# A change to a kernel

A Trainium2 kernel in Tile. Each change is traced through the code before it is run; then its result is given, and at the end why.

## The inputs

The reference program's inputs, by name, type and shape:

~~~text
L0_attn_x: float32 [2, 1024, 128]
L0_attn_ln_scale: float32 [128]
L0_attn_ln_bias: float32 [128]
L0_attn_wq: float32 [128, 128]
L0_attn_wk: float32 [128, 128]
L0_attn_wv: float32 [128, 128]
L0_ffn_gate_W: float32 [128, 8]
L0_ffn_W1: float32 [8, 128, 64]
L0_ffn_b1: float32 [8, 64]
L0_ffn_W2: float32 [8, 64, 128]
L0_ffn_b2: float32 [8, 128]
L0_ffn_Ws1: float32 [128, 64]
L0_ffn_bs1: float32 [64]
L0_ffn_Ws2: float32 [64, 128]
L0_ffn_bs2: float32 [128]
L0_ffn_route_scale: float32 []
L1_attn_Wq: float32 [128, 1024]
L1_attn_Wk: float32 [128, 512]
L1_attn_Wv: float32 [128, 512]
L1_attn_Wo: float32 [1024, 128]
L1_ffn_scale: float32 [128]
L1_ffn_gate_w: float32 [16, 128]
L1_ffn_gate_b: float32 [16]
L1_ffn_mlp1_w: float32 [16, 256, 128]
L1_ffn_mlp1_b: float32 [16, 256]
L1_ffn_mlp2_w: float32 [16, 128, 128]
L1_ffn_mlp2_b: float32 [16, 128]
~~~

## The kernel

This version passes the check below. Parts that the changes do not touch are left out, as marked.

~~~python
import math
from collections import Counter, defaultdict
from itertools import islice
from contextlib import ExitStack
import concourse.bass as bass
import concourse.tile as tile
from concourse import mybir
from concourse.masks import make_identity
F32 = mybir.dt.float32
F32R = mybir.dt.float32r
I32 = mybir.dt.int32
AF = mybir.ActivationFunctionType
ALU = mybir.AluOpType
AX = mybir.AxisListType
PE = mybir.EngineType.PE
PSUM = bass.MemoryType.PSUM
DRAM = bass.MemoryType.DRAM
D = 128
B = 2
T = 1024
NCHUNK = 4
CH = 512
TPC = 4
ORDER = """
# ... lines 25 to 28 left out
APART = (3, 4, 6, 7, 12, 14, 15, 18, 21, 22, 24, 26, 27, 28, 29, 30, 31)
INV_SQRT_D = 1.0 / float(D) ** 0.5
def cols(t, w=128):
    return slice(t * w, (t + 1) * w)
def run(*gens):
    for g in gens:
        for _ in g:
            pass
class Side:
    def __init__(self, net=None):
        self.q = []
        self.net = net
    def add(self, gen):
        self.q.append(gen)
    def step(self, n=1):
        while n > 0 and self.q:
            with ExitStack() as ctx:
                if self.net is not None:
                    for ins in self.net.marks.values():
                        ctx.enter_context(self.net.tc.issue_after(ins.ins))
                if next(self.q[0], self) is self:
                    self.q.pop(0)
                else:
                    n -= 1
    def drain(self):
        while self.q:
            self.step()
class Net:
    def __init__(self, tc, aps):
        self.tc = tc
        self.nc = tc.nc
        self.a = aps
    def pool(self, ctx, name, bufs=1, space=None, side=None):
        kw = {} if space is None else {"space": space}
        if space is not DRAM:
            kw["reuse_waits"] = "tile"
        if side is not None:
            kw["side"] = side
        return ctx.enter_context(self.tc.tile_pool(name=name, bufs=bufs, **kw))
    def setup(self, ctx):
# ... lines 69 to 71 left out
        self.nx = Counter()
        self.psu = None
        self.early = True
        self.const = self.pool(ctx, "const")
        self.small = self.pool(ctx, "small", 4)
# ... lines 77 to 81 left out
        self.x = [self.const.tile([128, TPC, D], F32, name=f"x_{c}") for c in range(NCHUNK)]
# ... lines 83 to 86 left out
        self.ident = self.const.tile([128, 128], F32, name="ident")
        make_identity(nc, self.ident)
        ones = self.tok.tile([128, CH], F32, tag="xT", name="ones")
        nc.vector.memset(ones, 1.0)
        self.ones_r = self.const.tile([128, 128], F32R, name="ones_r")
        nc.vector.tensor_copy(self.ones_r, ones[:, 0:128])
        self.ones = ones
    def pt(self, shape, name):
        return self.pst.tile(shape, F32, tag="t", name=name)
    def rsqrt(self, v, n, name):
        nc = self.nc
        y = self.small.tile([128, n], F32, tag="rsy", name=f"rs_{name}")
        w = self.small.tile([128, n], F32, tag="rsw", name=f"rw_{name}")
        nc.vector.tensor_single_scalar(w.bitcast(I32), v.bitcast(I32), 1, ALU.logical_shift_right)
        nc.vector.tensor_scalar(y.bitcast(I32), w.bitcast(I32), -1.0, float(0x5F3759DF), ALU.mult, ALU.add)
        for _ in range(3):
            nc.vector.tensor_mul(w, y, y)
            nc.vector.scalar_tensor_tensor(w, w, -0.5, v, ALU.mult, ALU.mult)
            nc.vector.scalar_tensor_tensor(y, w, 1.5, y, ALU.add, ALU.mult)
        return y
    def stats(self, srcs, name):
        nc = self.nc
        n = len(srcs)
        st = self.small.tile([128, n, nc.vector.BN_STATS_DIM], F32, tag="bnst", name=f"bs_{name}")
        mv = self.small.tile([128, n, 2], F32, tag="bnmv", name=f"mv_{name}")
        for i, src in enumerate(srcs):
            nc.vector.bn_stats(st[:, i, :], src)
            nc.vector.bn_aggr(mv[:, i, :], st[:, i, :])
            if i % 2 == 1:
                yield
        return mv
    def layer_norm(self, dsts, srcs, name, mul=1.0, eps=1e-5):
# ... lines 119 to 121 left out
        v = self.small.tile([128, n], F32, tag="rsv", name=f"rv_{name}")
# ... lines 123 to 125 left out
        for i in range(n):
# ... lines 127 to 129 left out
            if i % 2 == 1:
                yield
    def split(self, dst, src, lo=None):
        nc = self.nc
        nc.scalar.copy(dst[0], src)
        (lo or nc.vector).tensor_sub(dst[1], src, dst[0].bitcast(F32))
    def mm3(self, out, lhs, rhs, start=True, stop=True):
        for i, (l, r) in enumerate(((0, 0), (0, 1), (1, 0))):
            self.nc.tensor.matmul(out, lhsT=lhs[l], rhs=rhs[r], start=start and i == 0, stop=stop and i == 2)
    def transposes(self, dst, src):
        for t in range(TPC):
            self.nc.tensor.transpose(dst[:, cols(t)], src[:, t, :], self.ident)
    def attn0(self, ctx, cb, side_plan):
        nc, a = self.nc, self.a
        NG = 4
        wp = self.pool(ctx, "a0w")
        self.hot_r = wp.tile([128, CH], F32R, name="hot_r")
        nc.vector.tensor_copy(self.hot_r, self.ones)
        big = [self.pool(cb, "a0b0", side="right"), self.pool(ctx, "a0b1")]
        wk = self.pool(ctx, "a0wk", 2)
        ptp = self.pool(ctx, "a0pt", 8)
        ps_s = self.ps_s = self.pool(ctx, "a0s", 2, PSUM)
        def weight(name):
            return [wp.tile([128, 128], F32, name=name)] + [
                wp.tile([128, 128], F32R, name=f"{name}{i}") for i in range(2)
            ]
        wq, wk_, wq0, wk0 = (weight(x) for x in ("wq", "wk", "wq0s", "wk0s"))
        wv = wp.tile([128, 128], F32, name="wv")
        lnT = wp.tile([128, 2], F32, name="lnT")
        hm = wp.tile([128, 5], F32, name="hmask")
        mexp = [wp.tile([128, TPC, 128], F32R, name=f"mexp{i}") for i in range(2)]
        id_r = [wp.tile([128, 128], F32R, name=f"id_r{i}") for i in range(2)]
        lnsb = wp.tile([128, 2, D], F32, name="lnsb")
# ... lines 163 to 173 left out
        KS = [big[b].tile([128, NG, T], F32R, name=f"KS_{b}") for b in range(B)]
        V = [[big[b].tile([128, 4, 16, 32], F32, name=f"V_{b}_{i}") for i in range(2)] for b in range(B)]
        scratch = {}
        for k, c in [(0, 0), (1, 0), (1, 1), (0, 1), (1, 2), (1, 3), (0, 2), (0, 3)]:
            scratch[c, k] = self.dram.tile([NG, 4, 32, CH], F32, tag="a0d", name=f"{'qk'[k]}d_{c}", bufs=8)
        for c, k in list(scratch)[:3]:
            nc.sync.dma_start(out=scratch[c, k][:, :, 24:32, :], in_=self.hot_r.bitcast(F32))
        for x in mexp:
            nc.gpsimd.tensor_scalar_mul(x, self.ones.rearrange("p (t r) -> p t r", t=TPC), 0.0)
        nc.gpsimd.tensor_copy(id_r[0], self.ident)
        nc.gpsimd.tensor_scalar_mul(id_r[1], self.ident, hm[:, 4:5])
        self.load_x(2)
        self.load_x(3)
# ... lines 187 to 194 left out
        def prep_ln(cs, act=()):
# ... lines 196 to 198 left out
            v = self.small.tile([128, n], F32, tag="rsv", name=f"rv_a0_{cs[0]}")
            nc.vector.tensor_scalar(v, mv[:, :, 1], 1.000001, 1e-11, ALU.mult, ALU.add)
            rs = self.rsqrt(v, n, f"a0_{cs[0]}")
            if act:
                nm = self.small.tile([128, n], F32, tag="rsn", name=f"rn_a0_{cs[0]}")
                nc.vector.scalar_tensor_tensor(nm, mv[:, :, 0], -1.0, rs, ALU.mult, ALU.mult)
            yield
            for i, c in enumerate(cs):
                xn = xns[c] = self.tok.tile([128, TPC, D], F32, tag="xn", name=f"xn0_{c}")
                for t in range(TPC):
                    k = i * TPC + t
                    if c in act:
                        nc.scalar.activation(
                            xn[:, t, :], src[k], AF.Identity, bias=nm[:, k : k + 1], scale=rs[:, k : k + 1]
                        )
                    else:
                        nc.vector.tensor_scalar(
                            xn[:, t, :], src[k], mv[:, k, 0:1], rs[:, k : k + 1], ALU.subtract, ALU.mult
# ... lines 217 to 219 left out
        def prep_x0(c):
            tp = self.pt([128, CH], f"tp0_{c}")
            self.transposes(tp, xns[c])
            xT = self.tok.tile([128, CH], F32, tag="xT", name=f"xT0_{c}")
            xh = [self.hl.tile([128, CH], F32R, tag=f"fh{k}", name=f"xT{k}_{c}", bufs=3) for k in range(2)]
            nc.scalar.activation(xh[0], tp, AF.Identity, bias=lnT[:, 1:2], scale=lnT[:, 0:1])
            nc.vector.tensor_scalar(xT, tp, lnT[:, 0:1], lnT[:, 1:2], ALU.mult, ALU.add)
            nc.vector.tensor_sub(xh[1], xT, xh[0].bitcast(F32))
            xTs[c] = (xT, xh)
            yield
        def prep_x(c, dve=False):
            tp = self.pt([128, CH], f"tp0_{c}")
            self.transposes(tp, xns[c])
            xT = self.tok.tile([128, CH], F32, tag="xT", name=f"xT0_{c}")
            if dve:
                nc.vector.tensor_scalar(xT, tp, lnT[:, 0:1], lnT[:, 1:2], ALU.mult, ALU.add)
            else:
                nc.scalar.activation(xT, tp, AF.Identity, bias=lnT[:, 1:2], scale=lnT[:, 0:1])
            yield
            xh = [self.hl.tile([128, CH], F32R, tag=f"fh{k}", name=f"xT{k}_{c}", bufs=3) for k in range(2)]
# ... lines 240 to 242 left out
        def prep_q(c):
            p = self.pt([128, CH], f"pq_{c}")
            self.mm3(p, wq[1:], xTs[c][1])
            hl = [wk.tile([128, CH], F32R, tag=f"hl{k}", name=f"q{k}_{c}") for k in range(2)]
            self.split(hl, p)
            store(hl, (0, 0, 1), c, 0)
            if c < 2:
                qload(c)
            yield
        def qload(c):
            if c > 0:
                QM[c] = wk.tile([128, NG, CH], F32R, tag="QM", name=f"QM_{c}")
            bands(QM[c], scratch[c, 0], 0 if c else 1)
        def banded(dst, w, c, k):
            p = self.pt([128, CH], f"pb{k}_{c}")
            self.mm3(p, w[1:], xTs[c][1])
            t = wk.tile([128, CH], F32R, tag="bt", name=f"bt{k}_{c}")
            nc.scalar.activation(t, p, AF.Identity, bias=hm[:, 2 * k + 1 : 2 * k + 2], scale=hm[:, 2 * k : 2 * k + 1])
            nc.vector.tensor_sub(dst, p, t.bitcast(F32))
        def store(hl, order, c, k):
            d = scratch[c, k]
            for i, w in enumerate(order):
                nc.sync.dma_start(out=d[:, :, 8 * i : 8 * i + 8, :], in_=hl[w].bitcast(F32))
            return d
        def bands(dst, d, g0):
            nc.sync.dma_start(out=dst[:, g0:].bitcast(F32), in_=d[g0:].rearrange("g j r t -> (j r) g t"))
        def prep_k(c):
            p = self.pt([128, CH], f"pk_{c}")
            self.mm3(p, wk_[1:], xTs[c][1])
            hl = [wk.tile([128, CH], F32R, tag=f"hl{k}", name=f"k{k}_{c}") for k in range(2)]
            self.split(hl, p)
            bands(KS[c // 2][:, :, cols(c % 2, CH)], store(hl, (0, 1, 0), c, 1), 1 if c < 2 else 0)
            yield
        def prep_v(c):
            xT = xTs[c][0]
            p = self.pt([128, CH], f"pv_{c}")
            for t in range(TPC):
                nc.tensor.matmul(p[:, cols(t)], lhsT=xT[:, cols(t)], rhs=wv, start=True, stop=True)
            (nc.scalar.copy if c < 2 else nc.vector.tensor_copy)(
                V[c // 2][c % 2][:, :, :, 0:8], p.rearrange("p (t h d) -> p t h d", t=4, h=16)
            )
            yield
        def prep_res(c):
            xn = xns[c]
            nc.gpsimd.tensor_mul(xn, xn, lnsb[:, 0:1, :].to_broadcast([128, TPC, D]))
            nc.gpsimd.tensor_add(xn, xn, lnsb[:, 1:2, :].to_broadcast([128, TPC, D]))
            nc.gpsimd.tensor_add(self.x[c], self.x[c], xn)
            yield
        def prep(cs):
            yield from prep_ln(cs)
            for c in cs:
                yield from prep_x(c)
            for c in cs:
                yield from prep_k(c)
            for c in cs:
                yield from prep_q(c)
            for c in cs:
                yield from prep_v(c)
                yield from prep_res(c)
        QM = {}
        mxs = {}
        sts = []
        QX = {}
        def s_unit(n, t, h, pr):
            c, g = groups[n]
            if n not in mxs:
                mxs[n] = self.small.tile([128, 2, 4, TPC], F32, tag="mx", name=f"mx_{n}", bufs=3)
            ps = ps_s.tile([128, 2, CH], F32, tag="s", name=f"s_{n}_{t}_{h}_{pr}")
            for k in range(2):
                r = slice(32 * (2 * pr + k), 32 * (2 * pr + k) + 24)
                with ExitStack() as ctx:
                    if len(sts) > 5:
                        ctx.enter_context(self.tc.issue_after(sts[-5].ins))
                    self.last_s = nc.tensor.matmul(
                        ps[:, k, :], lhsT=QM[c][r, g, cols(t)], rhs=KS[c // 2][r, g, cols(h, CH)], start=True, stop=True
                    )
                if k == 0:
                    yield
            self.marks["V"] = nc.vector.tensor_reduce(
                mxs[n][:, h, 2 * pr : 2 * pr + 2, t : t + 1], ps, AX.X, ALU.max, negate=True
            )
        def dense(ps, k):
            for _ in range(k):
                nc.tensor.matmul(ps, lhsT=self.ones_r, rhs=self.hot_r, start=True, stop=True)
        def s_finish(n):
            m = mxs.pop(n)
            x = mexp[n % 2]
            nc.vector.tensor_tensor(
                x.rearrange("p t (j r) -> p j t r", j=4)[:, :, :, 24], m[:, 0], m[:, 1], ALU.min
            )
            def row():
                c, g = groups[n]
                ps = self.pt([128, CH], f"qx_{n}")
                nc.tensor.matmul(ps, lhsT=id_r[1], rhs=QM[c][:, g, :], start=True, stop=False)
                for t in range(TPC):
                    nc.tensor.matmul(ps[:, cols(t)], lhsT=x[:, t, :], rhs=id_r[0], start=False, stop=t == 3)
                QX[n] = wk.tile([128, CH], F32R, tag="QX", name=f"QX_{n}", bufs=3)
                nc.scalar.copy(QX[n], ps)
            due[now[0] + 4].append(row)
        pairs = [None, None]
        sts.clear()
        def st_unit(n, kt, j, wide=False):
            c, g = groups[n]
            if j % 2 == 0:
                pairs[0] = ptp.tile([128, 2, CH], F32, tag="pt", name=f"pt_{n}_{kt}_{j}")
                pairs[1] = ps_s.tile([128, 2, CH], F32, tag="s", name=f"stw_{n}_{kt}_{j}") if wide else None
            e = pairs[0][:, j % 2, :]
            w = pairs[1]
            ps = self.pt([128, CH], f"st_{n}_{kt}_{j}") if w is None else w[:, j % 2, :]
            sts.append(
                nc.tensor.matmul(
                    ps, lhsT=KS[c // 2][32 * j : 32 * j + 25, g, cols(kt)], rhs=QX[n][32 * j : 32 * j + 25, :],
                    start=True, stop=True,
                )
            )
            if w is None:
                self.marks["A"] = nc.scalar.activation(e, ps, AF.Exp, scale=INV_SQRT_D)
            elif j % 2 == 1:
                self.marks["A"] = nc.scalar.activation(pairs[0], w, AF.Exp, scale=INV_SQRT_D)
            return e
        avs = {}
        def av_half(n, kt, i, es):
            c, g = groups[n]
            if (kt, i) == (0, 0):
                avs[n] = self.psy.tile([128, CH], F32, tag="y", name=f"av_{n}")
            q = cols(i, 256)
            def av(j):
                return nc.tensor.matmul(
                    avs[n][cols(j, 32), q], lhsT=V[c // 2][kt // 4][:, kt % 4, 4 * g + j, :], rhs=es[j][:, q],
                    start=kt == 0 and i == 0, stop=kt == 7 and i == 1, tile_position=(0, 32 * j),
                )
            if (kt, i) == (0, 0):
                dense(avs[n], BURST)
            first = av(3)
            with self.tc.issue_after(first.ins):
                for j in (2, 1, 0):
                    av(j)
        def av_finish(n):
            o = wk.tile([128, CH], F32, tag="avs", name=f"avs_{n}", bufs=1)
            nc.scalar.copy(o, avs.pop(n))
            due[now[0] + 5].append(lambda: av_add(n, o))
        def av_add(n, o):
            c, g = groups[n]
            tp = self.pt([128, CH], f"avt_{n}")
            for t in range(TPC):
                nc.tensor.transpose(tp[:, cols(t)], o[:, cols(t)], self.ident)
            tv = tp.rearrange("p (t h e) -> p t h e", t=4, h=4)
            rz = self.small.tile([128, TPC, 4], F32, tag="rz", name=f"rz_{n}")
            nc.vector.reciprocal(rz, tv[:, :, :, 8])
            ov = self.small.tile([128, TPC, 4, 8], F32, tag="ov", name=f"ov_{n}", bufs=2)
# ... lines 393 to 395 left out
                )
            self.nx[("a0", c)] += 1
            xs = self.x[c][:, :, cols(g, 32)]
            nc.gpsimd.tensor_add(xs, xs, ov.rearrange("p t h e -> p t (h e)"))
        groups = [(c, g) for c in range(NCHUNK) for g in range(NG)]
        s_stream = [(n, t, h, pr) for n in range(16) for t in range(TPC) for h in range(2) for pr in range(2)]
        t_stream = [(n, kt, j) for n in range(16) for kt in range(8) for j in range(4)]
        LEAD = 19
        W0 = 22
        BURST = 5
        NW = 6
        AVLAG = 4
        hot = self.psy.tile([128, CH], F32, tag="y", name="hot")
        for _ in range(W0):
            nc.tensor.matmul(hot, lhsT=self.ones_r, rhs=self.hot_r, start=True, stop=True)
        run(prep_ln((0, 1), act=(1,)))
        run(prep_x(0), prep_x(1, True))
        QM[0] = wk.tile([128, NG, CH], F32R, tag="QM", name="QM_0")
        banded(QM[0][:, 0, :], wq0, 0, 0)
        for c in range(2):
            banded(KS[0][:, 0, cols(c, CH)], wk0, c, 1)
        side = Side(self)
        for g in (prep_k(0), prep_k(1), prep_q(0), prep_v(0), prep_v(1)):
            side.add(g)
        def warm(k):
            with self.tc.issue_after(self.last_s.ins):
                dense(hot, k)
        def s_gen():
            for n, t, h, pr in s_stream:
                yield from s_unit(n, t, h, pr)
                if (t, h, pr) == (3, 1, 1):
                    s_finish(n)
                yield
        sg = s_gen()
        now = [0]
        due = defaultdict(list)
        def tick():
            for f in due.pop(now[0], ()):
                f()
            now[0] += 1
        at = defaultdict(list)
        for n in range(16):
            for i in range(16):
                at[32 * n + 3 + AVLAG + (2 * i + 2 if i < 8 else 2 * i)].append((n, i // 2, i % 2))
        with self.tc.manual_schedule(engines={PE}):
            for u in range(2 * LEAD):
                next(sg)
                if u % 4 == 3 or u == 1:
                    warm(3 if side.q else NW)
                    side.step()
                tick()
            side.drain()
            for g in (prep_q(1), prep_res(0), prep_res(1)):
                side.add(g)
            es = {}
            over = False
            plan = {16: lambda: prep((2, 3))}
            plan.update(side_plan)
            u = 0
            while at or due:
                if over and u % 4 == 0:
                    dense(self.pt([128, CH], f"hot_{u}"), 1)
                if u in (136, 264):
                    qload(u // 128 + 1)
                if u in plan:
                    side.add(plan[u]())
                if u % (4 if u < 160 else 10 if u < 300 else 6) == 2:
                    if side.q:
                        side.step()
                        if not over and (u >= 160 or 16 < u < 54):
                            dense(self.pt([128, CH], f"hot_{u}"), 2)
                if u == 160:
                    assert not side.q
                if u < 9 and u % 2 == 0:
                    warm(2)
                if u < len(t_stream):
                    es[t_stream[u]] = st_unit(*t_stream[u], over)
                over = next(sg, True) is True
                if over and u % 4 == 1:
                    at[u + 2] = at.pop(u, []) + at.pop(u + 2, [])
                for n, kt, i in at.pop(u, ()):
                    av_half(n, kt, i, [es[n, kt, j] for j in range(4)])
                    if (kt, i) == (7, 1):
                        due[now[0] + 1].append(lambda n=n: av_finish(n))
                        if n == 7:
                            cb.close()
                tick()
                u += 1
            side.drain()
    def topk(self, sc, k, E, name):
# ... lines 486 to 488 left out
        s1 = self.small.tile([128, n, 1], F32, tag="tk1", name=f"tk1_{name}")
        eq = self.small.tile([128, n, E], F32, tag="tk2", name=f"tk2_{name}")
        work = self.small.tile([128, n, E], F32, tag="tk3", name=f"tk3_{name}")
        sel = self.small.tile([128, n, E], F32, tag="tk4", name=f"tk4_{name}")
        first = self.small.tile([128, n, 1], F32, tag="tk5", name=f"tk5_{name}")
        for i in range(k):
            cur = sc if i == 0 else work
            m = first if i == 0 else s1
            nc.vector.tensor_reduce(m, cur, AX.X, ALU.max)
            nc.vector.tensor_tensor(eq, cur, m.to_broadcast([128, n, E]), ALU.is_equal)
# ... lines 499 to 503 left out
            if i == 0:
                nc.vector.tensor_copy(sel, eq)
            else:
                nc.vector.tensor_add(sel, sel, eq)
            yield
        return sel, first
    def normalise(self, w, E, name):
        nc = self.nc
        n = w.shape[1]
        s = self.small.tile([128, n, 1], F32, tag="nrm", name=f"nrm_{name}")
        nc.vector.tensor_reduce(s, w[:, :, 0:E], AX.X, ALU.add)
        nc.vector.reciprocal(s, s)
        nc.vector.tensor_mul(w[:, :, 0:E], w[:, :, 0:E], s.to_broadcast([128, n, E]))
    def ffn0_weights(self):
# ... lines 518 to 520 left out
        self.f0gw = wp.tile([128, 8], F32, name="f0gw")
        self.f0w1 = [wp.tile([128, 576], F32, name="f0w1")] + [wp.tile([128, 576], F32R, name=f"f0w1{i}") for i in range(2)]
        self.f0b1 = wp.tile([128, 5], F32, name="f0b1")
        self.f0w2 = wp.tile([128, 5, 128], F32, name="f0w2")
        self.f0b2 = wp.tile([9, 128], F32, name="f0b2")
        self.f0rs = wp.tile([128, 1], F32, name="f0rs")
        self.idx = self.const.tile([128, 16], F32, name="idx")
# ... lines 528 to 536 left out
    def ffn0_front(self, c):
        nc = self.nc
        E = 8
        assert self.nx[("a0", c)] == 4
        xl = self.tok.tile([128, TPC, D], F32, tag="xn", name=f"f0xl_{c}")
# ... lines 542 to 544 left out
        def pt(shape, name):
            if self.psu is not None:
                return self.psu.tile(shape, F32, tag="v", name=name, bufs=1)
            return self.pt(shape, name)
        tp = pt([128, CH], f"f0tp_{c}")
        self.transposes(tp, xl)
        xT = self.tok.tile([128, CH], F32, tag="xT", name=f"f0T_{c}")
        nc.scalar.copy(xT, tp)
        yield
        xh = [self.hl.tile([128, CH], F32R, tag=f"fh{k}", name=f"f0x{k}_{c}", bufs=3) for k in range(2)]
# ... lines 555 to 557 left out
        for t in range(TPC):
            nc.tensor.matmul(lg[:, t, :], lhsT=xT[:, cols(t)], rhs=self.f0gw, start=True, stop=True)
        sc = self.small.tile([128, TPC, E], F32, tag="f0sc", name=f"f0sc_{c}")
        nc.scalar.activation(sc, lg, AF.Exp, scale=-1.0)
        nc.vector.tensor_scalar(sc, sc, 1.0, None, ALU.add)
        nc.vector.reciprocal(sc, sc)
        nc.vector.tensor_scalar(sc, sc, self.f0rs, None, ALU.mult)
        yield
        sel, _ = yield from self.topk(sc, 2, E, f"f0_{c}")
        g = self.small.tile([128, TPC, E + 1], F32, tag="f0g", name=f"f0g_{c}")
# ... lines 568 to 573 left out
        gT = self.hl.tile([E + 1, CH], F32, tag="fgT", name=f"f0gT_{c}", bufs=3)
        nc.scalar.copy(gT, gp)
        gd = self.dram.tile([E, CH], F32, tag="f0gd", name=f"f0gd_{c}", bufs=4)
        nc.sync.dma_start(out=gd, in_=gT[0:E])
        self.f0st[c] = (xh, gT, gd)
        yield
    def ffn0_up(self, c):
        nc, wk = self.nc, self.f0k
        xh, gT, gd = self.f0st[c]
        gb = [wk.tile([128, CH], F32, tag="f0gb", name=f"f0gb_{c}_{f}", bufs=4) for f in range(4)]
        for e in range(8):
            nc.sync.dma_start(
                out=gb[e // 2][cols(e % 2, 64), :], in_=gd[e : e + 1, :].to_broadcast([64, CH])
            )
        hs = []
        for f in (4, 0, 1, 2, 3):
            m = 128 if f < 4 else 64
            if self.psu is None:
                p = self.pt([128, CH], f"f0p_{c}_{f}")
            else:
                p = self.psu.tile([128, CH], F32, tag="u", name=f"f0p_{c}_{f}", bufs=3)
            self.mm3(p[:m], [w[:, 128 * f : 128 * f + m] for w in self.f0w1[1:]], xh)
            h = wk.tile([128, CH], F32, tag="f0h", name=f"f0h_{c}_{f}", bufs=8)
            nc.scalar.activation(h[:m], p[:m], AF.Gelu, bias=self.f0b1[:m, f : f + 1])
            if f < 4:
                (nc.gpsimd if f in (0, 2) else nc.vector).tensor_mul(h, h, gb[f])
            hs.append((h, m, f))
            if self.early:
                yield
        self.f0st[c] = (gT, hs)
        yield
    def ffn0_down(self, c):
        nc = self.nc
        gT, hs = self.f0st.pop(c)
        whole = self.early
        if whole:
            y = self.psy.tile([128, TPC, D], F32, tag="y", name=f"f0y_{c}")
        for t in range(TPC):
            yt = y[:, t, :] if whole else self.pt([128, D], f"f0y_{c}_{t}")
            nc.tensor.matmul(yt, lhsT=gT[:, cols(t)], rhs=self.f0b2, start=True, stop=False)
            for h, m, f in hs:
                nc.tensor.matmul(yt, lhsT=h[:m, cols(t)], rhs=self.f0w2[:m, f, :], start=False, stop=(f == 3))
            if not whole:
                xt = self.x[c][:, t, :]
# ... lines 618 to 624 left out
    def attn1_weights(self, ctx):
# ... lines 626 to 628 left out
        self.cos = wp.tile([128, T], F32, name="cos")
        self.sin = wp.tile([128, T], F32, name="sin")
        self.cmask = wp.tile([128, 128], F32, name="cmask")
        self.bmask = wp.tile([4, 4, 1], F32, name="bmask")
        self.a1wq = [wp.tile([128, 1024], F32R, name=f"a1wq{i}") for i in range(2)]
        self.a1wk = [wp.tile([128, 512], F32R, name=f"a1wk{i}") for i in range(2)]
        self.a1wvo = [wp.tile([128, 4, 256], F32R, name=f"a1wvo{i}") for i in range(2)]
        for ws, nm, i in ((self.a1wk, "a1wk", 0), (self.a1wq, "a1wq", 0), (self.a1wq, "a1wq", 1)):
            raw = self.tok.tile([128, CH], F32, tag="xT", name=f"r_{nm}{i}")
            ld(out=raw, in_=a[nm][:, cols(i, CH)])
            yield
            self.split([w[:, cols(i, CH)] for w in ws], raw, nc.gpsimd)
            yield
        for kv in range(4):
            raw = self.tok.tile([128, CH], F32, tag="xT", name=f"r_wvo{kv}")
# ... lines 644 to 646 left out
            p = self.pt([128, 256], f"wvo_{kv}")
            nc.tensor.matmul(p, lhsT=raw[:, 0:128], rhs=raw[:, 128:384], start=True, stop=True)
            self.split([w[:, kv, :] for w in self.a1wvo], p)
            yield
# ... lines 651 to 655 left out
    def attn1_pools(self, ctx):
        self.a1x = self.pool(ctx, "a1x", 1, side="right")
        self.a1p = self.pool(ctx, "a1p", 2, side="right")
        self.a1r = self.pool(ctx, "a1r", 2, side="right")
        self.a1k = self.pool(ctx, "a1wkp", 2, side="right")
    def attn1_x(self, b):
        return [self.a1x.tile([128, 2, CH], F32R, tag=f"a1xT{k}", name=f"a1xT{k}_{b}") for k in range(2)]
    def attn1_front(self, b, xh, i):
# ... lines 664 to 666 left out
        xl = self.tok.tile([128, TPC, D], F32, tag="xn", name=f"a1xl_{c}")
# ... lines 668 to 675 left out
    def rope(self, dst, p, i, name):
        nc, wk = self.nc, self.a1r
        cs = cols(i, CH)
        A = wk.tile([128, CH], F32, tag="rA", name=f"rA_{name}", bufs=2)
        Bt = wk.tile([128, CH], F32, tag="rB", name=f"rB_{name}")
        nc.vector.tensor_mul(A, p, self.cos[:, cs])
        nc.vector.tensor_mul(Bt[0:64], p[64:128], self.sin[64:128, cs])
        nc.vector.tensor_mul(Bt[64:128], p[0:64], self.sin[0:64, cs])
        nc.gpsimd.tensor_add(A, A, Bt)
        nc.scalar.copy(dst[0], A)
        nc.gpsimd.tensor_sub(dst[1], A, dst[0].bitcast(F32))
    def attn1_proj(self, b, kv, xh):
        nc, pp = self.nc, self.a1p
        K = [pp.tile([128, T], F32R, tag=f"K{k}", name=f"K{k}_{b}_{kv}") for k in range(2)]
        Q = [pp.tile([128, 2, T], F32R, tag=f"Q{k}", name=f"Q{k}_{b}_{kv}") for k in range(2)]
        V = pp.tile([128, 8, 2, 129], F32, tag="V", name=f"V_{b}_{kv}")
        def gen():
            nc.gpsimd.memset(V[:, :, :, 128:129], 1.0)
            for i in range(2):
                assert (b, i) in self.fronts
                xi = [w[:, i, :] for w in xh]
                p = self.pt([128, CH], f"kp_{b}_{kv}_{i}")
                self.mm3(p, [w[:, cols(kv)] for w in self.a1wk], xi)
                self.rope([w[:, cols(i, CH)] for w in K], p, i, f"k_{b}_{kv}_{i}")
                yield
                for h in range(2):
                    hh = 2 * kv + h
                    p = self.pt([128, CH], f"qp_{b}_{hh}_{i}")
                    self.mm3(p, [w[:, cols(hh)] for w in self.a1wq], xi)
                    self.rope([w[:, h, cols(i, CH)] for w in Q], p, i, f"q_{b}_{hh}_{i}")
                    yield
                for j in range(2):
                    p = self.pt([128, 2, 256], f"vp_{b}_{kv}_{i}_{j}")
                    for u in range(2):
                        self.mm3(
                            p[:, u, :], [w[:, i, cols(2 * j + u)] for w in xh], [w[:, kv, :] for w in self.a1wvo]
                        )
                    k0 = 4 * i + 2 * j
                    nc.scalar.copy(V[:, k0 : k0 + 2, :, 0:128], p.rearrange("p u (h d) -> p u h d", h=2))
                    yield
        return (K, Q, V), gen()
    def rows_apart(self, b, kv, qc):
        return 16 * b + 4 * kv + qc in APART
    def attn1_s(self, kvt, b, kv, qc, res):
        nc, wk = self.nc, self.a1k
        K, Q, V = kvt
        m = self.small.tile([128, 4], F32, tag="a1m", name=f"m_{b}_{kv}_{qc}")
        for t in range(2):
            qt = 2 * qc + t
            n = (qt + 1) * 128
            for h in range(2):
                col = m[:, 2 * h + t : 2 * h + t + 1]
                ini = -3.0e38
                for k0 in range(0, n, CH):
                    k1 = min(n, k0 + CH)
                    s = self.a1s.tile([128, CH], F32, tag="s", name=f"s_{b}_{kv}_{h}_{qt}_{k0}")
                    with ExitStack() as ctx:
                        if len(self.sts1) > 4:
                            ctx.enter_context(self.tc.issue_after(self.sts1[-4].ins))
                        nc.tensor.matmul(
                            s[:, 0 : k1 - k0], lhsT=Q[0][:, h, cols(qt)], rhs=K[0][:, k0:k1], start=True, stop=True
                        )
                    w = min(n - 128, k1) - k0
                    if w > 0:
                        pm = self.small.tile([128, 1], F32, tag="pm", name=f"pm_{b}_{kv}_{h}_{qt}_{k0}")
# ... lines 741 to 749 left out
        tp = self.pt([4, 128], f"mt_{b}_{kv}_{qc}")
        nc.tensor.transpose(tp, m, self.ident)
        if self.rows_apart(b, kv, qc):
            mb = wk.tile([128, 4, 128], F32, tag="mr", name=f"mb_{b}_{kv}_{qc}", bufs=3)
            nc.scalar.copy(mb[0:4, 0, :], tp)
            md = self.dram.tile([4, 128], F32, tag="a1md", name=f"md_{b}_{kv}_{qc}", bufs=4)
            nc.sync.dma_start(out=md, in_=mb[0:4, 0, :])
# ... lines 757 to 760 left out
        r = wk.tile([4, 4, 128], F32R, tag="mr", name=f"mr_{b}_{kv}_{qc}", bufs=3)
# ... lines 762 to 764 left out
    def attn1_st(self, kvt, b, kv, qc, kt, mr):
        nc, wk = self.nc, self.a1k
        K, Q, V = kvt
        last = kt == 2 * qc + 1
        w = 128 if last else 256
        q0 = 2 * qc * 128 + 256 - w
        p = self.pt([128, 2, 256], f"st_{b}_{kv}_{qc}_{kt}")
        o = p[:, :, 256 - w :]
        apart = self.rows_apart(b, kv, qc)
        for i, (l, r) in enumerate(((0, 0), (0, 1), (1, 0))):
            k = nc.tensor.matmul(
                o, lhsT=K[l][:, cols(kt)], rhs=Q[r][:, :, q0 : q0 + w], start=i == 0, stop=apart and i == 2
            )
        self.sts1.append(k)
        self.marks["E"] = k
        mv = mr.rearrange("p (h t) q -> p h (t q)", h=2)[:, :, 256 - w :]
        if not apart:
            nc.tensor.matmul(o, lhsT=self.ones_r[0:4, :], rhs=mv, start=False, stop=True)
        e = wk.tile([128, 2, 256], F32, tag="pt", name=f"pt_{b}_{kv}_{qc}_{kt}", bufs=4)
        if apart:
# ... lines 785 to 787 left out
        self.marks["A"] = k
        if kt >= 2 * qc:
            d = e[:, :, cols(kt - 2 * qc)]
            nc.gpsimd.affine_select(d, d, [[0, 2], [1, 128]], ALU.is_ge, 0.0, base=0, channel_multiplier=-1)
        return e
    def attn1_av(self, kvt, b, kv, qc, kt, e, acc):
        nc = self.nc
        V = kvt[2]
        for t in range(2):
            qt = 2 * qc + t
            if kt > qt:
                continue
            if kt == 0:
                if t == 0:
                    o = self.a1o.tile([128, CH], F32, tag="o", name=f"o_{b}_{kv}_{qt}")
                else:
                    o = self.psy.tile([128, CH], F32, tag="y", name=f"o_{b}_{kv}_{qt}")
                acc[t] = o[:, 0:258].rearrange("p (h d) -> p h d", h=2)
            for h in range(2):
                nc.tensor.matmul(
                    acc[t][:, h, :], lhsT=e[:, h, cols(t)], rhs=V[:, kt, h, :],
                    start=(kt == 0 and h == 0), stop=(kt == qt and h == 1),
                )
            if kt == qt:
                self.nx[("a1", 2 * b + qt // 4)] += 1
                rz = self.small.tile([128, 2, 1], F32, tag="a1rz", name=f"rz_{b}_{kv}_{qt}")
                nc.vector.reciprocal(rz, acc[t][:, :, 128:129])
                xt = self.x[2 * b + qt // 4][:, qt % 4, :]
                w = self.a1k.tile([128, 2, 128], F32, tag="fin", name=f"w_{b}_{kv}_{qt}", bufs=1)
# ... lines 817 to 820 left out
    def attn1(self, first, first_gen, xh, side_plan):
# ... lines 822 to 829 left out
        def proj_stream():
            for bk in order:
                if bk == (0, 0):
                    g = first_gen
                    pdone[bk] = 5
                else:
                    if bk[1] == 0:
                        extra.drain()
# ... lines 838 to 842 left out
        def s_stream():
            for b, kv, qc in units:
                need = 5 if qc < 2 else 10
                while pdone.get((b, kv), 0) < need:
                    next(ps)
                yield from self.attn1_s(kvts[(b, kv)], b, kv, qc, mres)
        ps = proj_stream()
        next(ps)
        ss = s_stream()
        lead = 0
        lag = []
        step = 0
        for u, (b, kv, qc) in enumerate(units):
# ... lines 856 to 858 left out
            while (b, kv, qc) not in mres:
                next(ss)
                lead += 1
            mr = mres.pop((b, kv, qc))
            acc = {}
            for kt in range(2 * qc + 2):
                e = self.attn1_st(kvt, b, kv, qc, kt, mr)
                step += 1
                while lead < 13 + step * 28 // 20:
                    next(ss, None)
                    lead += 1
                k, r = divmod(max(step - 3, 0), 20)
                want = min(5, 2 * step) + 10 * k + (min(10, r * 10 // 12 + 1) if step >= 3 else 0)
                while sum(pdone.values()) - 5 < want:
                    if next(ps, 1) == 1:
                        break
                extra.step()
                lag.append((kvt, b, kv, qc, kt, e, acc))
                if len(lag) > 1:
                    self.attn1_av(*lag.pop(0))
        for args in lag:
            self.attn1_av(*args)
        extra.drain()
    def ffn1_weights(self):
        nc, a = self.nc, self.a
        wp = self.f1wp
        E = 16
        ld = nc.sync.dma_start
        self.f1w1 = [wp.tile([128, E, 128], F32R, name=f"f1w1{i}") for i in range(2)]
        self.f1w2 = [wp.tile([128, E, 128], F32R, name=f"f1w2{i}") for i in range(2)]
        self.f1gw = wp.tile([128, E], F32, name="f1gw")
        self.f1gb = wp.tile([128, E], F32, name="f1gb")
        self.f1b1 = wp.tile([128, E], F32, name="f1b1")
        self.f1b2 = wp.tile([E, 128], F32, name="f1b2")
        self.f1sc = wp.tile([128, 1], F32, name="f1sc")
# ... lines 894 to 898 left out
        for nm, ws in (("f1w1", self.f1w1), ("f1w2", self.f1w2)):
            for q in range(4):
                raw = self.tok.tile([128, CH], F32, tag="xT", name=f"{nm}r{q}").rearrange("p (e i) -> p e i", e=4)
                ld(out=raw, in_=a[nm][:, 4 * q : 4 * q + 4, :])
                h, l = [w[:, 4 * q : 4 * q + 4, :] for w in ws]
                if ws is self.f1w1:
                    self.split((h, l), raw, nc.gpsimd)
                else:
                    nc.scalar.mul(h, raw, 8.0)
                    nc.vector.scalar_tensor_tensor(l, raw, 8.0, h.bitcast(F32), ALU.mult, ALU.subtract)
# ... lines 909 to 911 left out
    def ffn1_front(self, c):
        nc = self.nc
        E = 16
# ... lines 915 to 917 left out
        v = self.small.tile([128, 2 * TPC], F32, tag="f1v", name=f"f1v_{c}")
        nc.vector.tensor_scalar(v[:, 0:TPC], mv[:, :, 1], 1e-5, None, ALU.add)
        nc.vector.scalar_tensor_tensor(v[:, TPC:], v[:, 0:TPC], 1e-5, mv[:, :, 1], ALU.mult, ALU.add)
        rs = self.rsqrt(v, 2 * TPC, f"f1_{c}")
        yield
        xl = self.tok.tile([128, TPC, D], F32, tag="xl", name=f"f1xl_{c}")
        tt = self.tok.tile([128, TPC, D], F32, tag="xn", name=f"f1tt_{c}")
# ... lines 925 to 933 left out
        xT = self.tok.tile([128, CH], F32, tag="xT", name=f"f1T_{c}")
        nc.scalar.mul(xT, tp, self.f1sc)
        yield
        xh = [self.hl.tile([128, CH], F32R, tag=f"fh{k}", name=f"f1x{k}_{c}", bufs=3) for k in range(2)]
# ... lines 938 to 940 left out
        for t in range(TPC):
            nc.tensor.matmul(lg[:, t, :], lhsT=xT[:, cols(t)], rhs=self.f1gw, start=True, stop=True)
        g = self.small.tile([128, TPC, E], F32, tag="f1g", name=f"f1g_{c}")
        nc.vector.tensor_add(g, lg, self.f1gb.unsqueeze(1).to_broadcast([128, TPC, E]))
# ... lines 945 to 953 left out
        gT = self.hl.tile([E, CH], F32, tag="fgT", name=f"f1gT_{c}", bufs=3)
        nc.scalar.copy(gT, gp)
        gd = self.dram.tile([E, CH], F32, tag="f1gd", name=f"f1gd_{c}", bufs=4)
        nc.sync.dma_start(out=gd, in_=gT)
        self.f1st[c] = (xh, gT, gd)
        yield
    def ffn1_back(self, c, wk, pu, out):
        nc = self.nc
        E = 16
        LAG, PO = 7, (1, 3)
        F7 = 7.0 / (1.0 + math.exp(-1.702 * 7.0))
        xh, gT, gd = self.f1st.pop(c)
        gbs = []
        def bcast(e):
            gb = wk.tile([128, CH], F32, tag="f1gb", name=f"f1gb_{c}_{e}", bufs=8)
            nc.sync.dma_start(out=gb, in_=gd[e : e + 1, :].to_broadcast([128, CH]))
            gbs.append(gb)
        for e in range(4):
            bcast(e)
        y = self.psy.tile([128, CH], F32, tag="y", name=f"f1y_{c}")
        nc.tensor.matmul(y, lhsT=self.f1b2, rhs=gT, start=True, stop=False)
        hs = []
        for e in range(E + LAG):
            if e + 4 < E:
                bcast(e + 4)
            if e < E:
                p = pu.tile([128, CH], F32, tag="u", name=f"f1p_{c}_{e}")
                self.mm3(p, [w[:, e, :] for w in self.f1w1], xh)
                f = wk.tile([128, CH], F32, tag="f", name=f"f1f_{c}_{e}", bufs=5)
                nc.scalar.activation(f, p, AF.Gelu_apprx_sigmoid, bias=self.f1b1[:, e : e + 1])
                nc.vector.scalar_tensor_tensor(f, f, F7, gbs[e], ALU.min, ALU.mult)
                hs.append(f)
            d = e - 1
            if 0 <= d < E:
                fs = [wk.tile([128, CH], F32R, tag=f"fs{k}", name=f"f1s{k}_{c}_{d}", bufs=8) for k in range(2)]
                self.split(fs, hs[d], nc.gpsimd if d % 5 in PO else nc.vector)
                hs[d] = fs
            d = e - LAG
            if d >= 0:
                self.mm3(y, [w[:, d, :] for w in self.f1w2], hs[d], start=False, stop=d == E - 1)
            yield
        yT = wk.tile([128, CH], F32, tag="f1yT", name=f"f1yT_{c}")
        nc.scalar.copy(yT, y)
        yield
        tp = self.pt([128, TPC, D], f"f1ytp_{c}")
        for t in range(TPC):
            nc.tensor.transpose(tp[:, t, :], yT[:, cols(t)], self.ident)
        res = self.tok.tile([128, TPC, D], F32, tag="xl", name=f"res_{c}")
        nc.vector.tensor_add(res, self.x[c], tp)
        nc.sync.dma_start(out=out[c], in_=res)
        yield
def interleave(main, *sides, ratio=1):
    s = Side()
    for g in sides:
        s.add(g)
    for _ in main:
        s.step(ratio)
    s.drain()
def held(net, gen):
    while True:
        with ExitStack() as ctx:
            for ins in net.marks.values():
                ctx.enter_context(net.tc.issue_after(ins.ins))
            if next(gen, gen) is gen:
                return
        yield
def later(gen, n):
    for _ in range(n):
        yield
    yield from gen
# ... lines 1024 to 1026 left out
    def dump():
        for c in range(NCHUNK):
            tc.nc.sync.dma_start(out=out[c], in_=n.x[c])
# ... lines 1030 to 1071 left out
                def front1():
                    xh[1] = n.attn1_x(1)
                    yield from n.attn1_front(1, xh[1], 0)
                    yield from n.attn1_front(1, xh[1], 1)
                def weights1():
                    cr.close()
                    n.f1wp = n.pool(c2, "f1w")
                    yield from n.ffn1_weights()
# ... lines 1080 to 1141 left out
def kernel(**inputs):
# ... lines 1143 to 1148 left out
    for k, v in arrays.items():
        aps[k] = nc.dram_tensor(f"in_{k}", v.shape, mybir.dt.from_np(v.dtype), kind="ExternalInput").ap()
    aps["out"] = nc.dram_tensor("out_0", (B * T, D), F32, kind="ExternalOutput").ap()
# ... lines 1152 to 1156 left out
~~~

## The check

Each version is built for the chip and then run in the instruction-level simulator with its race detector on. The run must end, and the outputs must be finite and agree with the reference within bounds. A version can fail by a data race, a semaphore race, a deadlock, NaN or inf, wrong values, a read of memory that it has not written, or a refusal by the build. The simulator fills memory that was never written with NaN and refuses most reads of bytes that still belong to an earlier tile. Tile gives a tile its slot at its first write; tiles of one tag take their slots in the order in which the code first writes them, while other ready work may be reordered; a deadlock over slots is found when the kernel is built. The race detector takes semaphore waits and drains, with what follows from them, as order. Queue order serves between TensorE's matmuls and transposes, except in the row-tile case below; on another engine it does not order a compute instruction's write after an earlier compute instruction's read, whatever the distance. It also counts as data races, when nothing orders them, two engines on one PSUM bank and 32-partition quadrant, reads included; two matmuls from different row tiles of one tiling mode into one bank and quadrant; and two Pool instructions in which different Q7 cores both read or both write the same 16 partitions, the cores being counted from each operand's start partition. A wait on an engine's compute instruction covers its earlier compute instructions. Most reads of SBUF or PSUM bytes last written under another tensor's name are refused, padding included.

## Change 1, to the kernel above

~~~diff
--- before.py
+++ after.py
@@ -324,54 +324,56 @@
         def dense(ps, k):
             for _ in range(k):
                 nc.tensor.matmul(ps, lhsT=self.ones_r, rhs=self.hot_r, start=True, stop=True)
-        def s_finish(n):
-            m = mxs.pop(n)
+        def s_finish(n, v):
+            m = mxs[n] if v == 0 else mxs.pop(n)
             x = mexp[n % 2]
+            ts = slice(2 * v, 2 * v + 2)
             nc.vector.tensor_tensor(
-                x.rearrange("p t (j r) -> p j t r", j=4)[:, :, :, 24], m[:, 0], m[:, 1], ALU.min
+                x.rearrange("p t (j r) -> p j t r", j=4)[:, :, ts, 24], m[:, 0, :, ts], m[:, 1, :, ts], ALU.min
             )
             def row():
                 c, g = groups[n]
-                ps = self.pt([128, CH], f"qx_{n}")
-                nc.tensor.matmul(ps, lhsT=id_r[1], rhs=QM[c][:, g, :], start=True, stop=False)
-                for t in range(TPC):
-                    nc.tensor.matmul(ps[:, cols(t)], lhsT=x[:, t, :], rhs=id_r[0], start=False, stop=t == 3)
-                QX[n] = wk.tile([128, CH], F32R, tag="QX", name=f"QX_{n}", bufs=3)
-                nc.scalar.copy(QX[n], ps)
+                ps = self.pt([128, 256], f"qx_{n}_{v}")
+                nc.tensor.matmul(ps, lhsT=id_r[1], rhs=QM[c][:, g, cols(v, 256)], start=True, stop=False)
+                for t in range(2):
+                    nc.tensor.matmul(ps[:, cols(t)], lhsT=x[:, 2 * v + t, :], rhs=id_r[0], start=False, stop=t == 1)
+                QX[n, v] = wk.tile([128, 256], F32R, tag="QX", name=f"QX_{n}_{v}", bufs=4)
+                nc.scalar.copy(QX[n, v], ps)
             due[now[0] + 4].append(row)
         pairs = [None, None]
         sts.clear()
-        def st_unit(n, kt, j, wide=False):
+        def st_unit(n, v, kp, j, wide=False):
             c, g = groups[n]
             if j % 2 == 0:
-                pairs[0] = ptp.tile([128, 2, CH], F32, tag="pt", name=f"pt_{n}_{kt}_{j}")
-                pairs[1] = ps_s.tile([128, 2, CH], F32, tag="s", name=f"stw_{n}_{kt}_{j}") if wide else None
+                pairs[0] = ptp.tile([128, 2, CH], F32, tag="pt", name=f"pt_{n}_{v}_{kp}_{j}")
+                pairs[1] = ps_s.tile([128, 2, CH], F32, tag="s", name=f"stw_{n}_{v}_{kp}_{j}") if wide else None
             e = pairs[0][:, j % 2, :]
             w = pairs[1]
-            ps = self.pt([128, CH], f"st_{n}_{kt}_{j}") if w is None else w[:, j % 2, :]
-            sts.append(
-                nc.tensor.matmul(
-                    ps, lhsT=KS[c // 2][32 * j : 32 * j + 25, g, cols(kt)], rhs=QX[n][32 * j : 32 * j + 25, :],
+            ps = self.pt([128, CH], f"st_{n}_{v}_{kp}_{j}") if w is None else w[:, j % 2, :]
+            r = slice(32 * j, 32 * j + 25)
+            for k in range(2):
+                mm = nc.tensor.matmul(
+                    ps[:, cols(k, 256)], lhsT=KS[c // 2][r, g, cols(2 * kp + k)], rhs=QX[n, v][r, :],
                     start=True, stop=True,
                 )
-            )
+            sts.append(mm)
             if w is None:
                 self.marks["A"] = nc.scalar.activation(e, ps, AF.Exp, scale=INV_SQRT_D)
             elif j % 2 == 1:
                 self.marks["A"] = nc.scalar.activation(pairs[0], w, AF.Exp, scale=INV_SQRT_D)
             return e
         avs = {}
-        def av_half(n, kt, i, es):
+        def av_half(n, v, kt, es):
             c, g = groups[n]
-            if (kt, i) == (0, 0):
+            begin = (v, kt) == (0, 0)
+            if begin:
                 avs[n] = self.psy.tile([128, CH], F32, tag="y", name=f"av_{n}")
-            q = cols(i, 256)
             def av(j):
                 return nc.tensor.matmul(
-                    avs[n][cols(j, 32), q], lhsT=V[c // 2][kt // 4][:, kt % 4, 4 * g + j, :], rhs=es[j][:, q],
-                    start=kt == 0 and i == 0, stop=kt == 7 and i == 1, tile_position=(0, 32 * j),
+                    avs[n][cols(j, 32), cols(v, 256)], lhsT=V[c // 2][kt // 4][:, kt % 4, 4 * g + j, :],
+                    rhs=es[j][:, cols(kt % 2, 256)], start=begin, stop=(v, kt) == (1, 7), tile_position=(0, 32 * j),
                 )
-            if (kt, i) == (0, 0):
+            if begin:
                 dense(avs[n], BURST)
             first = av(3)
             with self.tc.issue_after(first.ins):
@@ -399,8 +401,8 @@
             nc.gpsimd.tensor_add(xs, xs, ov.rearrange("p t h e -> p t (h e)"))
         groups = [(c, g) for c in range(NCHUNK) for g in range(NG)]
         s_stream = [(n, t, h, pr) for n in range(16) for t in range(TPC) for h in range(2) for pr in range(2)]
-        t_stream = [(n, kt, j) for n in range(16) for kt in range(8) for j in range(4)]
-        LEAD = 19
+        t_stream = [(n, v, kp, j) for n in range(16) for v in range(2) for kp in range(4) for j in range(4)]
+        LEAD = 11
         W0 = 22
         BURST = 5
         NW = 6
@@ -423,8 +425,8 @@
         def s_gen():
             for n, t, h, pr in s_stream:
                 yield from s_unit(n, t, h, pr)
-                if (t, h, pr) == (3, 1, 1):
-                    s_finish(n)
+                if t % 2 == 1 and (h, pr) == (1, 1):
+                    s_finish(n, t // 2)
                 yield
         sg = s_gen()
         now = [0]
@@ -436,7 +438,7 @@
         at = defaultdict(list)
         for n in range(16):
             for i in range(16):
-                at[32 * n + 3 + AVLAG + (2 * i + 2 if i < 8 else 2 * i)].append((n, i // 2, i % 2))
+                at[32 * n + 3 + AVLAG + (2 * i + 2 if i < 8 else 2 * i)].append((n, i // 8, i % 8))
         with self.tc.manual_schedule(engines={PE}):
             for u in range(2 * LEAD):
                 next(sg)
@@ -473,9 +475,9 @@
                 over = next(sg, True) is True
                 if over and u % 4 == 1:
                     at[u + 2] = at.pop(u, []) + at.pop(u + 2, [])
-                for n, kt, i in at.pop(u, ()):
-                    av_half(n, kt, i, [es[n, kt, j] for j in range(4)])
-                    if (kt, i) == (7, 1):
+                for n, v, kt in at.pop(u, ()):
+                    av_half(n, v, kt, [es[n, v, kt // 2, j] for j in range(4)])
+                    if (v, kt) == (1, 7):
                         due[now[0] + 1].append(lambda n=n: av_finish(n))
                         if n == 7:
                             cb.close()
~~~

### Trace

1. The diff, hunk by hunk.
- `s_finish(n, v)`: runs twice per group. Writes column 24 of half of `mexp[n % 2]`. PSUM tag "t" is [128,256]. Tag "QX" is [128,256], bufs 3→4.
- `st_unit`: two 256-column matmuls per "t" or "s" slice; `es` is keyed (n, v, kp, j).
- `av_half`: accumulates in `avs[n]` (tag "y") by query half v, and kt runs 0..7 inside each half.
- `t_stream` is reordered; `LEAD` 19→11.
- `s_gen` calls `s_finish` after t=1 and t=3.
- The `at` entries become (i//8, i%8), and the consumer reads `es[n, v, kt // 2, j]`.

2. Counting `next(sg)`. Each unit costs two calls, one for the `yield` at k==0 and one for the `yield` in `s_gen`. Unit m finishes on call 2m+1 (0-based). The prologue has 22 calls with `now`=u. In the main loop, trip u makes call 22+u with `now`=22+u, and `tick()` comes last in the trip.
- `s_finish(n,0)` follows unit 16n+7, call 32n+15. Its `row` is due at `now` 32n+19, so main u=32n−3 (prologue trip 19 for n=0).
- `s_finish(n,1)` is call 32n+31, and its row comes at u=32n+13.

3. Does `QX[n, v]` exist before `st_unit` reads it? Reads of (n,0) start at u=32n and reads of (n,1) at u=32n+16. Both rows come three trips earlier. The old code had `row` at `now` 35, u=−3, the same margin. For n=15: call 511 is u=489, the row is at 493, the first read at 496. No KeyError arises. A QX tile lives about 19 trips with one written every 16, so four slots suffice.

4. `es` keys. Key (n,v,kp,j) is made at u=32n+16v+4kp+j.
- i=0: u=32n+9, needs 32n+3.
- i=7: u=32n+23, needs 32n+15.
- i=8: u=32n+23, needs (1,0,3) at 32n+19.
- i=15: u=32n+37, needs 32n+31.

In the tail, `at.pop(u) + at.pop(u + 2)` keeps the order. Lifetimes of the `pt` pairs match the old ones (kp takes the place of kt), so 8 slots hold.

5. Columns. `ps[:, cols(k, 256)]` holds key tile 2kp+k. `av` reads `es[j][:, cols(kt % 2, 256)]` with kp=kt//2, so kt=5 gives kp=2, k=1, key tile 5. `m[:, 0, :, ts]` is [128,4,2] and matches the output slice. The row writes `ps[:, cols(t)]` from `x[:, 2 * v + t, :]` over `QM[c][:, g, cols(v, 256)]`, which is consistent.

6. PSUM flags. In `st_unit` both matmuls have `start=True, stop=True`. The Trainium skill, "PSUM — Partial Sum Buffer", states that first_mm clears the bits and not the data, so the first half survives. Both use the same row slice `r`, hence one row tile. In `avs[n]`, `begin` clears each quadrant's bank once per j. (0,1..7) add in columns 0:256. (1,0) finds clear bits in 256:512 and overwrites the `dense` data, and (1,1..7) add.

7. `mexp[n % 2]` reuse. Half v is written at call 32n+15+16v and read four ticks later. The next write comes 64 calls on, and Tile tracks the tile. The other columns were zeroed by the `tensor_scalar_mul`. For v=0 the `mx` reads cover t=0,1 only, after units 0..7 wrote them.

8. `LEAD` shortens the prologue, which moves side work against the streams. The condition `u % 4 == 3 or u == 1` holds at u=1,3,7,11,15,19, giving six `side.step()` calls. The queue holds five one-yield generators: `prep_k(0)`, `prep_k(1)`, `prep_q(0)`, `prep_v(0)`, `prep_v(1)`. They finish at u=1,3,7,11,15, as before.
- Unit 2 (h=1) starts at call 4 and reads `KS[0][r, 0, ...]`, written by `banded`.
- Group 1 starts at call 32, main u=10, after `prep_q(0)`.

9. `QM[c]` for later chunks. Group 4 (c=1) starts at call 128, u=106; `prep_q(1)` runs at u=2. Group 8 (c=2) starts at call 256, u=234; `qload(2)` is at u=136. Group 12 starts at u=362; `qload(3)` is at u=264.

10. Slot question: tag "QM" sits in `wk` with 2 slots. `qload(2)` at u=136 needs QM_0 released. The last reader of QM_0 is `row` for (3,1), at u=96+13=109 (formerly 93), still before 136. `qload(3)` at 264 needs QM_1, last read by row (7,1) at u=237. No slot is awaited from a later instruction.

11. `prep((2, 3))` is queued at u=16, and steps come at u%4==2.
- `prep_res(0)` is at 6 and `prep_res(1)` at 10.
- The prep is done by u=160 by `assert not side.q`, whose cadence depends on u alone and is unchanged.
- `qload(2)` reading `scratch[2, 0]` has the same position against `prep_q(2)`.
- `KS[1]` is first read at u=234, later than the old 218.

12. `over` timing. The generator has 512 yielding calls, so call 512 returns True: u=490 (old u=474). `st_unit` at u=490 receives the old `over`=False with j=2, and u=491 has j=3 with `pairs[1]` None. From u=492 (j=0) the wide path is taken. Old: 474%4=2, the same phase.
- Wide path: `w[:, j % 2, :]` gives each j its own 2 KiB bank, so row tiles stay apart.
- "s" slots: the last `s_unit` reduce is at u=489, before the first wide tile.
- Row (15,1) at u=493 uses tag "t" beside `dense(self.pt(...))`, which frees at once.

13. PE order against slots. `manual_schedule(engines={PE})` keeps code order on PE. Each "t" tile in `row` is written by PE and released by `nc.scalar.copy`, which needs only those matmuls and a QX slot whose readers were issued about 45 trips earlier. `issue_after(sts[-5].ins)` points backward; `sts` still gains one entry per unit. The pool sizes of `pst` and `psy`, `side_plan` and part of `av_add` are left out. `avs[n]` allocation (32n+9) and `av_finish` (32n+38) keep their trips, so "y" occupancy is unchanged.

14. Operands and space. The `row` matmuls are F32R with 256 and 128 columns, and the `st_unit` ones F32R with 256 columns into offsets 0 and 1024 bytes. `av` operands are F32 with 256 columns. QX space falls from 3×2048=6144 to 4×1024=4096 bytes per partition. A [128,256] "t" tile is padded to a bank, and `nc.scalar.copy(QX[n, v], ps)` reads only the 256 written columns. `cb.close()` fires at (1,7) of n=7, u=261, after the last reads of `KS[0]` (u=255) and `V[0]`.

15. Weighing. No certain fault was found. The riskiest new access is the (1,0) write into `avs[n][cols(j, 32), cols(v, 256)]` without start. It is closed by `start=begin`, which cleared that bank's bits with no matmul touching those columns in between. Next is the QX lookup, closed by the three-trip margin that `LEAD = 11` and `due[now[0] + 4]` give. A residual risk lies in slot ordering under the unseen pool sizes. The version is expected to pass.

Verdict before the run: it passes the check (chance of passing: 85 in 100).

### Result

The version passed the check. It also gave the right result on a Trainium2 chip.

## Why change 1 passed

A near version failed with a data race:

~~~text
PsumBankConflict: PSUM bank conflict (core 0): PE WRITE(st_0_0_0_0_438) and the earlier PE WRITE(st_0_0_0_0_438) both use PSUM bank 1, partitions 0-31, and nothing orders them: the earlier instruction is PE instruction #102 and engine PE is only synchronized with PE instructions through #97. PSUM collision: two Tensor Engine matmuls from different row tiles (stationary operands at SBUF partitions 0 and 32, tiling mode 32x128) write the same PSUM bank quadrant (partitions 0-127 and 0-127) without ordering. The PE array runs different row tiles of one tiling mode concurrently; on trn2 this is NRT error 1004 (PSUM_COLLISION) at 4 or more fp32 columns per matmul and silently wrong sums at 1-2 co [cut]
~~~

From that version to this one (the hunks that bear on the fault; 4 others are left out):

~~~diff
--- before.py
+++ after.py
@@ -343,21 +343,22 @@
         pairs = [None, None]
         sts.clear()
-        def st_unit(n, v, kt, pr, wide=False):
+        def st_unit(n, v, kp, j, wide=False):
             c, g = groups[n]
-            if pr == 0:
-                pairs[0] = ptp.tile([128, 2, CH], F32, tag="pt", name=f"pt_{n}_{v}_{kt}")
-                pairs[1] = ps_s.tile([128, 2, CH], F32, tag="s", name=f"stw_{n}_{v}_{kt}") if wide else None
-            e = pairs[0][:, pr, :]
+            if j % 2 == 0:
+                pairs[0] = ptp.tile([128, 2, CH], F32, tag="pt", name=f"pt_{n}_{v}_{kp}_{j}")
+                pairs[1] = ps_s.tile([128, 2, CH], F32, tag="s", name=f"stw_{n}_{v}_{kp}_{j}") if wide else None
+            e = pairs[0][:, j % 2, :]
             w = pairs[1]
-            ps = self.pt([128, CH], f"st_{n}_{v}_{kt}_{pr}") if w is None else w[:, pr, :]
+            ps = self.pt([128, CH], f"st_{n}_{v}_{kp}_{j}") if w is None else w[:, j % 2, :]
+            r = slice(32 * j, 32 * j + 25)
             for k in range(2):
-                r = slice(64 * pr + 32 * k, 64 * pr + 32 * k + 25)
                 mm = nc.tensor.matmul(
-                    ps[:, cols(k, 256)], lhsT=KS[c // 2][r, g, cols(kt)], rhs=QX[n, v][r, :], start=True, stop=True
+                    ps[:, cols(k, 256)], lhsT=KS[c // 2][r, g, cols(2 * kp + k)], rhs=QX[n, v][r, :],
+                    start=True, stop=True,
                 )
             sts.append(mm)
             if w is None:
                 self.marks["A"] = nc.scalar.activation(e, ps, AF.Exp, scale=INV_SQRT_D)
-            elif pr == 1:
+            elif j % 2 == 1:
                 self.marks["A"] = nc.scalar.activation(pairs[0], w, AF.Exp, scale=INV_SQRT_D)
             return e
~~~

The weak place is `st_unit`, which now puts two matmuls into one PSUM bank: `ps` holds 512 fp32 columns, and `ps[:, cols(k, 256)]` takes its halves. The Trainium skill, "PSUM — Partial Sum Buffer", states the deciding rule: matmuls from different row tiles of one tiling mode must not write the same bank and quadrant at once; in the near version disjoint columns did not help.

The line that keeps it right is `r = slice(32 * j, 32 * j + 25)`, placed outside the `k` loop. Both matmuls read `KS` and `QX` from the same start partition, so they share one row tile and queue order serves. Only the key tile, `cols(2 * kp + k)`, varies.

The near version set `r = slice(64 * pr + 32 * k, 64 * pr + 32 * k + 25)` inside the loop. For pr=0 that gives start partitions 0 and 32, both writing `st_0_0_0_0`. These are the tile and partitions the message names. Message and skill page agree on error 1004 from 4 fp32 columns up, and each matmul wrote 256. That version on a chip: not run.

The unchanged `s_unit` also moves `r` with `k`, but `ps[:, k, :]` gives each matmul its own bank of a `[128, 2, CH]` tile.

The trace in hindsight. Step 6 decided it: "the same row slice `r`, hence one row tile". Step 15 ranked the `avs[n]` flags as riskiest and left this access out.

Step 13 is false in the tail: "keep their trips". `over` now turns at u=490 instead of 474, so the `u % 4 == 1` shift changes. `av_finish` for n=14 moves from 488 to 486, and the `avs[15]` allocation from 491 to 489. For n=15, `av_finish` is at 520 in both versions, not 518. Step 4's "match the old ones" fails there too: for n=14 the last reads of the `pt` pairs of v=1, kp=1, 2 and 3 come at 477, 481 and 485 instead of 479, 483 and 487.

Steps 11 and 13 rested on left-out lines (`side_plan`, the `pst` and `psy` sizes). The successful build settles step 15's doubt about slot ordering.

To carry over. When a change splits one matmul into several that write column ranges of the same PSUM bank and quadrant, check the start partition of each stationary operand: in one tiling mode they must share a row tile, have separate banks, or be ordered by a wait or an explicit drain.
